# A change to a kernel

A Trainium2 kernel in raw Bass. Each change is traced through the code before it is run; then its result is given, and at the end why.

## The inputs

The reference program's inputs, by name, type and shape:

~~~text
x: float32 [64, 64, 128]
ctx_1024: float32 [64, 64, 128]
mask_BxS2_ik1: int32 [64, 64]
L0_attn_W_qkv: float32 [384, 128]
L0_attn_W_proj: float32 [128, 128]
L0_xattn_Wq: float32 [128, 128]
L0_xattn_bq: float32 [128]
L0_xattn_Wk: float32 [128, 128]
L0_xattn_bk: float32 [128]
L0_xattn_Wv: float32 [128, 128]
L0_xattn_bv: float32 [128]
L0_xattn_Wo: float32 [128, 128]
L0_xattn_bo: float32 [128]
L0_xattn_temperature: float32 [16, 1, 1]
L0_ffn_router_w: float32 [8, 128]
L0_ffn_router_b: float32 [8]
L0_ffn_gate_w: float32 [8, 512, 128]
L0_ffn_up_w: float32 [8, 512, 128]
L0_ffn_down_w: float32 [8, 128, 512]
L1_attn_Wq: float32 [128, 1024]
L1_attn_Wk: float32 [128, 1024]
L1_attn_Wv: float32 [128, 1024]
L1_attn_Wo: float32 [1024, 128]
L1_attn_bo: float32 [128]
L1_ffn_clip_x: float32 [1]
L1_ffn_clip_down: float32 [1]
L1_ffn_w_gate: float32 [352, 128]
L1_ffn_w_up: float32 [352, 128]
L1_ffn_w_down: float32 [128, 352]
~~~

## The kernel

This version passes the check below. Parts that the changes do not touch are left out, as marked.

~~~python
from contextlib import ExitStack
import numpy as np
import concourse.bass as bass
from concourse import mybir
P = 128
B, T, C = 64, 64, 128
NU = B * T // P
H = 16
D0 = C // H
EPS = 1e-5
NEG = -1e30
F32 = mybir.dt.float32
# ... lines 13 to 16 left out
AX = mybir.AxisListType
# ... lines 18 to 21 left out
    step(0, 0, prev=False, nxt=True)
# ... lines 23 to 27 left out
def run_blocks_far(eng, n_blocks, prologue, step, epilogue):
    prologue()
    step(0, 0, prev=False, nxt=2)
# ... lines 31 to 33 left out
    for blk in range(n_blocks - 3, n_blocks):
        step(blk, blk % 2, prev=True, nxt=min(2, n_blocks - 1 - blk))
    epilogue()
def wait_here(eng, sem, value, passed):
    eng.wait_ge(sem, value)
    eng.sem_inc(passed, 1)
def all_statistics(nc, dve, k, stats, mv, var_eps, stats_done, var_ready):
    for reads, write in ((k.X, lambda u: nc.vector.bn_stats(stats[:, u, :], k.X[:, u, :])),
# ... lines 42 to 45 left out
        dve.wait_ge(stats_done, 1 if reads is k.X else 2)
    nc.vector.tensor_scalar(var_eps[:], mv[:, :, 1], EPS, None, ALU.add).then_inc(var_ready, 1)
# ... lines 48 to 50 left out
def load_phase(nc, k):
    with ExitStack() as ctx:
# ... lines 53 to 58 left out
        def _(sp):
            for _, staged, name in narrowed:
                sp.dma_start(staged[:], k.d[name]).then_inc(staged_in, 16)
            sp.dma_start(k.ident[:], k.d["c_ident"]).then_inc(k.loaded, 16)
            sp.dma_start(k.ones_row[:], k.d["c_ones_row"]).then_inc(k.loaded, 16)
            sp.dma_start(k.X[:], k.d["x"].rearrange("(u r) t d -> (r t) u d", r=2)).then_inc(k.loaded, 16)
        @block.vector
        def _(dve):
            dve.wait_ge(staged_in, 16 * len(narrowed))
            for dst, staged, _ in narrowed:
                nc.vector.tensor_copy(dst[:], staged[:])
def narrow_attention_phase(nc, k, cross):
    UB = 4
    NB = NU // UB
# ... lines 73 to 84 stand in the diff
        def sb(name, shape, dt=F32):
            return ctx.enter_context(nc.sbuf_tensor(f"{n}_{name}", shape, dt))
        def ps(name, shape):
            return ctx.enter_context(nc.psum_tensor(f"{n}_{name}_ps", shape, F32))
        def sem(name):
# ... lines 90 to 108 stand in the diff
        var_eps = sb("var_eps", [P, UB])
        minus_half = sb("minus_half", [P, UB])
# ... lines 111 to 163 stand in the diff
        def ahead(blk, u, p, by):
            return (blk, u + by, p) if u + by < UB else (blk + 1, u + by - UB, 1 - p)
# ... lines 166 to 337 stand in the diff
            def evacuate_xT(nb):
                act.wait_ge(xnT_ps, nb + 1)
# ... lines 340 to 377 stand in the diff
                                     scale=1.0 if cross else float(D0) ** -0.5).then_inc(e_ready, 1)
            def evacuate_e(blk, u):
                n_ = blk * UB + u
                act.wait_ge(et_ps, n_ + 1)
                if later(blk, 1) or u >= 2:
# ... lines 383 to 414 stand in the diff
                for u in range(UB):
                    last = nc.vector.bn_stats(stats[:, u, :], k.X[:, nb * UB + u, :])
                last.then_inc(stats_done, 1)
                wait_here(dve, stats_done, nb * 2 + 1, passed)
# ... lines 419 to 422 left out
                nc.vector.tensor_scalar(var_eps[:], mv[:, :, 1], EPS, None, ALU.add).then_inc(var_ready, 1)
            def normalise(nb):
                dve.wait_ge(rstd_ready, nb + 1)
# ... lines 426 to 430 left out
                last.then_inc(xn_ready, 1)
            def subtract_max(blk, u):
                n_ = blk * UB + u
                dve.wait_ge(s_ps, n_ + 1)
                src = S_ps[u % 2][:].rearrange("p r (j t) -> p (r j) t", t=T)
                nc.vector.tensor_reduce(row_max[:, u % 2, :], src, AX.X, ALU.max).then_inc(max_done, 1)
                dve.wait_ge(max_done, n_ + 1)
# ... lines 438 to 465 stand in the diff
                dve.wait_ge(k.loaded, 3 * 16)
                statistics(0)
                normalise(0)
                dve.wait_ge(weights, 16 * N_WEIGHTS)
                if cross:
                    nc.vector.reciprocal(temp[:], temp[:]).then_inc(q_tables, 1)
# ... lines 472 to 500 stand in the diff
    F = 512
    FC = F // P
# ... lines 503 to 505 left out
        def sb(name, shape, dt=F32):
            return ctx.enter_context(nc.sbuf_tensor(f"m0_{name}", shape, dt))
# ... lines 508 to 517 left out
def router_phase(nc, k, LG, gate_w, up_w, down_w, w_loaded):
    UB = 4
    NB = NU // UB
    NE = 8
    d = k.d
    with ExitStack() as ctx:
        def sb(name, shape, dt=F32):
            return ctx.enter_context(nc.sbuf_tensor(f"r_{name}", shape, dt))
        def sem(name):
            return nc.alloc_semaphore(f"r_{name}")
# ... lines 528 to 532 left out
        minus_half = sb("minus_half", [P, NU])
        rstd = sb("rstd", [P, NU])
        xn = sb("xn", [P, 2, UB, C])
        xnT = sb("xnT", [P, 2, UB * P])
# ... lines 537 to 539 left out
        setup = sem("setup")
        stats_done = sem("stats_done")
        var_ready = sem("var_ready")
        rstd_ready = sem("rstd_ready")
        xn_ready = sem("xn_ready")
# ... lines 545 to 549 left out
        passed = sem("passed")
        block = ctx.enter_context(nc.Block())
        def later(blk, least):
            return not isinstance(blk, int) or blk >= least
# ... lines 554 to 560 left out
        def _(sp):
# ... lines 562 to 565 left out
            def body(blk, p):
                wait_here(sp, xn_ready, blk + 1, passed)
                rows = k.xn_rows[bass.ds(blk * (UB * P), UB * P), :].rearrange("(u t) c -> t u c", t=P)
                sp.dma_start(rows, xn[:, p]).then_inc(kept[p], 16)
# ... lines 570 to 573 left out
        def _(pool):
            nc.gpsimd.memset(minus_half[:], -0.5).then_inc(setup, 1)
            pool.wait_ge(setup, 1)
# ... lines 577 to 592 left out
            def transpose_x(blk, p):
                pe.wait_ge(xn_ready, blk + 1)
                if later(blk, 2):
                    pe.wait_ge(xnT_ready, blk - 1)
                for u in range(UB):
                    mm = nc.tensor.transpose(T_ps[p][:, u * P:(u + 1) * P], xn[:, p, u, :], k.ident[:])
                mm.then_inc(xnT_ps, 1)
# ... lines 600 to 609 left out
        def _(act):
            def evacuate_xT(blk, p):
                act.wait_ge(xnT_ps, blk + 1)
                if later(blk, 2):
                    act.wait_ge(l_ps, blk - 1)
                nc.scalar.activation(xnT[:, p, :], T_ps[p][:], ACT.Copy).then_inc(xnT_ready, 1)
# ... lines 616 to 642 left out
def plan_phase(nc, k, LG, experts, tokens):
# ... lines 644 to 648 left out
    with ExitStack() as ctx:
        def sb(name, shape, dt=F32):
            return ctx.enter_context(nc.sbuf_tensor(f"p_{name}", shape, dt))
        def sem(name):
            return nc.alloc_semaphore(f"p_{name}")
# ... lines 654 to 721 left out
        def _(dve):
# ... lines 723 to 747 left out
            src = 0
            reach = 1
            while reach < NU:
# ... lines 751 to 753 left out
                src, reach = 1 - src, reach * 2
# ... lines 755 to 800 left out
def expert_phase(nc, k, experts, tokens, gate_w, up_w, down_w, w_loaded, NT):
# ... lines 802 to 804 left out
    with ExitStack() as ctx:
        def sb(name, shape, dt=F32):
            return ctx.enter_context(nc.sbuf_tensor(f"e_{name}", shape, dt))
        def ps(name):
            return ctx.enter_context(nc.psum_tensor(f"e_{name}_ps", [P, 512], F32))
        def sem(name):
            return nc.alloc_semaphore(f"e_{name}")
# ... lines 812 to 819 left out
        G_ps = [ps(f"G{i}") for i in range(2)]
# ... lines 821 to 836 left out
        passed = sem("passed")
        block = ctx.enter_context(nc.Block())
        def later(t, least):
            return not isinstance(t, int) or t >= least
# ... lines 841 to 967 left out
def wide_attention_phase(nc, k):
    UB = 2
    NB = NU // UB
    BB = 2 * UB
    TOK = UB * P
    D1 = 64
    G = H // 4
# ... lines 975 to 978 left out
        def sb(name, shape, dt=F32):
            return ctx.enter_context(nc.sbuf_tensor(f"{n}_{name}", shape, dt))
        def ps(name, shape):
            return ctx.enter_context(nc.psum_tensor(f"{n}_{name}_ps", shape, F32))
        def sem(name):
            return nc.alloc_semaphore(f"{n}_{name}")
        where = sb("where", [P, 2, 2, UB], I32)
        expert_rows = sb("expert_rows", [P, 2, 2, UB, C])
        wq = sb("wq", [P, G, 2, P])
        wk = sb("wk", [P, G, 2, P])
        wv = sb("wv", [P, G, 4 * D1])
        wo = sb("wo", [P, G, 2, C])
        bo = sb("bo", [1, C])
        cos = sb("cos", [P, T])
        sin = sb("sin", [P, T])
        parity = sb("parity", [P, 2])
# ... lines 995 to 997 left out
        minus_half = sb("minus_half", [P, UB])
        rstd = sb("rstd", [P, UB])
        xn = sb("xn", [P, UB, C])
        xnT = sb("xnT", [P, 2, TOK])
# ... lines 1002 to 1006 left out
        KT = sb("KT", [P, 2, 2, TOK])
        V = sb("V", [P, 2, BB, 2, P])
        row_max = sb("row_max", [P, 2, BB])
        row_sum = sb("row_sum", [P, 2 * BB])
        rsum = sb("rsum", [P, 2, 2 * BB])
        E = sb("E", [P, 2, 512])
        ET = sb("ET", [P, 2, 512])
        OT = sb("OT", [P, 2, 2, TOK])
        Q_ps = ps("Q", [P, 512])
        K_ps = ps("K", [P, 512])
        V_ps = ps("V", [P, 512])
        S_ps = ps("S", [P, 512])
        ET_ps = ps("ET", [P, 512])
        PV_ps = ps("PV", [P, 2, 512])
        Y_ps = ps("Y", [P, 512])
        weights = sem("weights")
        setup = sem("setup")
# ... lines 1024 to 1028 left out
        rstd_ready = sem("rstd_ready")
        xn_ready = sem("xn_ready")
        xnT_ps = sem("xnT_ps")
        xnT_ready = sem("xnT_ready")
        q_ps = sem("q_ps")
        k_ps = sem("k_ps")
        v_ps = sem("v_ps")
# ... lines 1036 to 1041 left out
        v_ready = sem("v_ready")
        s_ps = sem("s_ps")
        max_done = sem("max_done")
        d_ready = sem("d_ready")
        e_ready = sem("e_ready")
        sum_done = sem("sum_done")
        rsum_ready = sem("rsum_ready")
        en_ready = sem("en_ready")
        et_ps = sem("et_ps")
        et_ready = sem("et_ready")
        pv_ps = sem("pv_ps")
        ot_ready = sem("ot_ready")
        y_ps = sem("y_ps")
        x_done = sem("x_done")
        passed = sem("passed")
        N_WEIGHTS = 8
# ... lines 1058 to 1060 left out
        def later(blk, least):
            return not isinstance(blk, int) or blk >= least
# ... lines 1063 to 1069 left out
            def power(nb):
                pool.wait_ge(var_ready, nb + 1)
                nc.gpsimd.tensor_tensor(rstd[:], var_eps[:], minus_half[:], ALU.pow).then_inc(rstd_ready, 1)
# ... lines 1073 to 1087 left out
            def normalise_e(blk, g):
                n_ = blk * G + g
                pool.wait_ge(rsum_ready, n_ + 1)
                e = E[:, g % 2, :].rearrange("p (r t) -> p r t", t=T)
                nc.gpsimd.tensor_tensor(e, e, rsum[:, g % 2, :].unsqueeze(2).broadcast_to([P, 2 * BB, T]), ALU.mult)\
                    .then_inc(en_ready, 1)
# ... lines 1094 to 1129 left out
            def transpose_x(nb, p):
                pe.wait_ge(xn_ready, nb + 1)
                if later(nb, 1):
                    pe.wait_ge(pq_ready, nb * G)
                for u in range(UB):
                    mm = nc.tensor.transpose(Q_ps[:, u * P:(u + 1) * P], xn[:, u, :], k.ident[:])
                mm.then_inc(xnT_ps, 1)
# ... lines 1137 to 1234 left out
            def evacuate_xT(nb, p):
                act.wait_ge(xnT_ps, nb + 1)
                if later(nb, 2):
                    act.wait_ge(v_ps, (nb - 1) * G)
                nc.scalar.activation(xnT[:, p, :], Q_ps[:, 0:TOK], ACT.Copy).then_inc(xnT_ready, 1)
# ... lines 1240 to 1428 left out
    UB = 4
    NB = NU // UB
    BB = 2 * UB
    TOK = UB * P
# ... lines 1433 to 1435 left out
        def sb(name, shape, dt=F32):
            return ctx.enter_context(nc.sbuf_tensor(f"{n}_{name}", shape, dt))
        def ps(name, shape):
            return ctx.enter_context(nc.psum_tensor(f"{n}_{name}_ps", shape, F32))
        def sem(name):
            return nc.alloc_semaphore(f"{n}_{name}")
        ctxT = sb("ctxT", [P, 2, TOK])
# ... lines 1443 to 1448 left out
        minus_half = sb("minus_half", [P, NU])
        rstd = sb("rstd", [P, NU])
        xn = sb("xn", [P, 2, UB, C])
        xnT = sb("xnT", [P, 2, TOK])
        row_max = sb("row_max", [P, 2, UB])
        row_sum = sb("row_sum", [P, UB])
        rsum = sb("rsum", [P, 2, UB])
        E = sb("E", [P, 2, UB, T])
        ET = sb("ET", [T, TOK])
        xT_ps = ps("xT", [P, 512])
        S_ps = [ps(f"S{i}", [P, 512]) for i in range(2)]
        ET_ps = ps("ET", [P, 512])
        PV_ps = ps("PV", [P, 512])
        loaded = sem("loaded")
        ctx_in = [sem("ctx_in0"), sem("ctx_in1")]
        setup = sem("setup")
        stats_done = sem("stats_done")
        var_ready = sem("var_ready")
        rstd_ready = sem("rstd_ready")
        xn_ready = sem("xn_ready")
        xnT_ps = sem("xnT_ps")
        xnT_ready = sem("xnT_ready")
        s_ps = sem("s_ps")
        pad_ready = sem("pad_ready")
        max_done = sem("max_done")
        sum_done = sem("sum_done")
        d_ready = sem("d_ready")
        e_ready = sem("e_ready")
        en_ready = sem("en_ready")
        et_ps = sem("et_ps")
        et_ready = sem("et_ready")
        pv_ps = sem("pv_ps")
        x_done = sem("x_done")
        passed = sem("passed")
        block = ctx.enter_context(nc.Block())
        def later(blk, least):
            return not isinstance(blk, int) or blk >= least
# ... lines 1486 to 1488 left out
            def load_ctx(nb, p):
                if later(nb, 2):
                    wait_here(sp, pv_ps, nb - 1, passed)
                sp.dma_start(ctxT[:, p, :], d["ctxT"][:, bass.ds(nb * TOK, TOK)]).then_inc(ctx_in[p], 16)
                sp.dma_start(ctxK[:, p, :, :], d["ctxK"][:, bass.ds(nb * BB, BB), :]).then_inc(ctx_in[p], 16)
# ... lines 1494 to 1507 left out
            def transpose_x(nb, p):
                pe.wait_ge(xn_ready, nb + 1)
                if later(nb, 1):
                    pe.wait_ge(xnT_ready, nb)
                for u in range(UB):
                    mm = nc.tensor.transpose(xT_ps[:, u * P:(u + 1) * P], xn[:, p, u, :], k.ident[:])
                mm.then_inc(xnT_ps, 1)
# ... lines 1515 to 1545 left out
            def prologue():
                transpose_x(0, 0)
                transpose_x(1, 1)
                pe.wait_ge(pad_ready, 1)
                scores(0, 0)
# ... lines 1551 to 1560 left out
            def evacuate_xT(nb, p):
                act.wait_ge(xnT_ps, nb + 1)
                if later(nb, 2):
                    act.wait_ge(s_ps, nb - 1)
                nc.scalar.activation(xnT[:, p, :], xT_ps[:], ACT.Copy).then_inc(xnT_ready, 1)
# ... lines 1566 to 1568 left out
            def prologue():
                evacuate_xT(0, 0)
                evacuate_xT(1, 1)
                exponentials(0, 0)
# ... lines 1573 to 1632 left out
def quantised_ffn_phase(nc, k):
    UB = 4
    NB = NU // UB
    TOK = UB * P
    I = k.d["L1_ffn_w_down"].shape[1]
    NC = (I + P - 1) // P
    ROWS = [min(P, I - c * P) for c in range(NC)]
    n = "q1"
    d = k.d
    with ExitStack() as ctx:
        def sb(name, shape, dt=F32):
            return ctx.enter_context(nc.sbuf_tensor(f"{n}_{name}", shape, dt))
        def ps(name, shape, dt=F32):
            return ctx.enter_context(nc.psum_tensor(f"{n}_{name}_ps", shape, dt))
        def sem(name):
            return nc.alloc_semaphore(f"{n}_{name}")
# ... lines 1649 to 1663 left out
        minus_half = sb("minus_half", [P, NU])
# ... lines 1665 to 1669 left out
        scale = sb("scale", [P, 2])
# ... lines 1671 to 1681 left out
        T_ps = ps("T", [P, 1024], BF16)
        G_ps = [ps(f"G{i}", [P, 512]) for i in range(2)]
# ... lines 1684 to 1686 left out
        setup = sem("setup")
        stats_done = sem("stats_done")
        var_ready = sem("var_ready")
        rstd_ready = sem("rstd_ready")
# ... lines 1691 to 1719 left out
        passed = sem("passed")
        out_d = k.out.rearrange("(u r) t d -> (r t) u d", r=2)
        block = ctx.enter_context(nc.Block())
        def later(blk, least):
            return not isinstance(blk, int) or blk >= least
# ... lines 1725 to 1811 left out
        def _(act):
# ... lines 1813 to 1823 left out
            def up(blk, p):
# ... lines 1825 to 1832 left out
                for c in range(NC):
# ... lines 1834 to 1838 left out
                    nc.scalar.activation(act_g[0:ROWS[c], r, :], G_ps[r][0:ROWS[c], :], ACT.Silu,
                                         scale=gu_scale[0:ROWS[c], c:c + 1]).then_inc(silu_ready, 1)
# ... lines 1841 to 1849 left out
        def _(dve):
# ... lines 1851 to 1954 left out
            def output(blk, p):
# ... lines 1956 to 1959 left out
                nc.vector.tensor_tensor(y3, D_ps[p][:].rearrange("p (u c) -> p u c", c=C),
                                        out_row[:].unsqueeze(1).broadcast_to([P, UB, C]), ALU.mult).then_inc(y_scaled, 1)
                dve.wait_ge(y_scaled, blk + 1)
                nc.vector.tensor_tensor(y3, y3, k.X[:, bass.ds(blk * UB, UB), :], ALU.add).then_inc(y_ready, 1)
# ... lines 1964 to 1974 left out
def decoder_kernel(nc, dram, out):
# ... lines 1976 to 1978 left out
    with ExitStack() as ctx:
        def sb(name, shape, dt=F32):
            return ctx.enter_context(nc.sbuf_tensor(name, shape, dt))
        k.X = sb("X", [P, NU, C])
        k.ident = sb("ident", [P, P])
        k.ones_row = sb("ones_row", [1, 512])
        k.causal_queries = sb("causal_queries", [P, P], BF16)
        k.causal_keys = sb("causal_keys", [P, 512], BF16)
# ... lines 1987 to 1990 left out
        k.xn_rows = nc.dram_tensor("xn_rows", (NU * P, C), F32, kind="Internal").ap()
# ... lines 1992 to 1994 left out
        run_phase(nc, narrow_attention_phase, k, cross=False)
        run_phase(nc, narrow_attention_phase, k, cross=True)
# ... lines 1997 to 2000 left out
def constants():
# ... lines 2002 to 2004 left out
    return {
# ... lines 2006 to 2008 left out
        "c_rank": np.tile(8.0 - np.arange(8, dtype=np.float32), (P, 1)),
        "c_tile_no": np.tile(np.arange(2 * NU + 8, dtype=np.float32), (P, 1)),
        "c_row_no": np.tile(np.arange(P, dtype=np.float32), (P, 1)),
        "c_token_no": (np.arange(NU)[None, None, :] * P + np.arange(P)[:, None, None]).astype(np.float32),
        "c_of_batch": (np.arange(P)[None, :] // T == np.arange(2)[:, None]).astype(np.float32),
        "c_ones_row": np.ones((1, 512), np.float32),
        "c_causal_queries": np.tile(np.eye(T), (2, 2)).astype(np.float32),
# ... lines 2016 to 2022 stand in the diff
def laid_out(inputs):
    a = {name: np.asarray(v) for name, v in inputs.items()}
    f = {"x": a["x"], "ctxT": a["ctx_1024"].reshape(B * T, C).T,
         "ctxK": a["ctx_1024"].transpose(1, 0, 2), "mask": a["mask_BxS2_ik1"].reshape(NU, 2, T).transpose(1, 0, 2).reshape(2, NU * T)}
    for n in ("w_gate", "w_up", "w_down"):
        f[f"L1_ffn_{n}"] = a[f"L1_ffn_{n}"]
    f["L1_ffn_clips"] = np.broadcast_to(np.stack([a["L1_ffn_clip_x"], a["L1_ffn_clip_down"]], 1), (P, 2))
    qkv = a["L0_attn_W_qkv"]
# ... lines 2031 to 2042 stand in the diff
    for n in ("gate_w", "up_w"):
        f[f"L0_ffn_{n}"] = a[f"L0_ffn_{n}"].transpose(2, 0, 1).reshape(C, -1)
    f["L0_ffn_down_w"] = a["L0_ffn_down_w"].reshape(8, C, 4, P).transpose(3, 0, 2, 1).reshape(P, -1)
    for n in "qk":
        f[f"L1_attn_w{n}"] = a[f"L1_attn_W{n}"].reshape(C, 4, 4, 32, 2).transpose(0, 1, 4, 2, 3).reshape(C, 4, 2, P)
# ... lines 2048 to 2064 left out
~~~

## The check

Each version is built for the chip and then run in the instruction-level simulator with its race detector on. The run must end, and the outputs must be finite and agree with the reference within bounds. A version can fail by a data race, a semaphore race, a deadlock, NaN or inf, wrong values, a read of memory that it has not written, or a refusal by the build. The simulator fills memory that was never written with NaN and refuses most reads of bytes that still belong to an earlier tile.

## Change 1, to the kernel above

~~~diff
--- before.py
+++ after.py
@@ -73,12 +73,9 @@
     BB = 2 * UB
     TOK = UB * P
     HALF = H // 2
-    PAIRS = HALF // 2
-    QUADS = H // 4
-    ROWS = 2 * H // 2
-    POOL_ROWS = 8
+    PAIRS = H // 2
     LAG = 2
-    QW = 2 * 2 * D0
+    VW = 2 * D0 + 2
     n = "x0" if cross else "a0"
     d = k.d
     with ExitStack() as ctx:
@@ -90,19 +87,17 @@
             return nc.alloc_semaphore(f"{n}_{name}")
         wq = sb("wq", [P, C])
         wk = sb("wk", [P, C])
-        wv = sb("wv", [P, C])
+        wv = sb("wv", [P, 2, C // 2])
         wo = sb("wo", [P, C])
-        wo_of = sb("wo_of", [P, 2, C])
-        parity = sb("parity", [P, 2])
         bq = sb("bq", [P, 1])
         bk = sb("bk", [P, 1])
-        bv = sb("bv", [1, C])
+        bv = sb("bv", [P, 1])
         bo = sb("bo", [1, C])
+        bias_row = sb("bias_row", [P, C])
         temp = sb("temp", [P, 1])
         qscale = sb("qscale", [P, 1])
+        qbias = sb("qbias", [P, 1])
         of_head = sb("of_head", [P, HALF])
-        q_factor = sb("q_factor", [P, HALF])
-        q_offset = sb("q_offset", [P, HALF])
         ctxT = sb("ctxT", [P, 2, TOK])
         stats = sb("stats", [P, UB, 6])
         mv = sb("mv", [P, UB, 2])
@@ -111,53 +106,57 @@
         rstd = sb("rstd", [P, UB])
         xn = sb("xn", [P, UB, C])
         xnT = sb("xnT", [P, TOK])
-        QX = sb("QX", [P, 2, BB, HALF * T])
-        KT = sb("KT", [P, 2, TOK])
-        V = sb("V", [P, 2, BB, QUADS * (P + QW)])
-        row_max = sb("row_max", [P, 2, ROWS])
-        E = sb("E", [P, 2, ROWS * T])
-        ET = sb("ET", [P, 2, ROWS * T])
-        row_sum = sb("row_sum", [P, ROWS])
-        rsum = sb("rsum", [P, 2, ROWS])
-        OT = sb("OT", [P, 2, 2, TOK])
+        QT = sb("QT", [P, 2, TOK])
+        KT = sb("KT", [P, TOK])
+        KX = sb("KX", [P, 2, BB, HALF * T])
+        VB = sb("VB", [P, 2, BB * PAIRS, VW])
+        row_max = sb("row_max", [P, 2, H])
+        E = sb("E", [P, 2, H * T])
+        ET = sb("ET", [P, 2, PAIRS * P])
+        rsum = sb("rsum", [P, H])
+        O = sb("O", [P, 2, UB, C])
+        OT = sb("OT", [P, TOK])
         S_ps = [ps(f"S{i}", [P, 2, 512]) for i in range(2)]
-        ET_ps = ps("ET", [P, 2 * 512])
+        ET_ps = ps("ET", [P, PAIRS * P])
         PV_ps = ps("PV", [P, 512])
         G_ps = ps("G", [P, 512])
         weights = sem("weights")
         ctx_in = [sem("ctx_in0"), sem("ctx_in1")]
-        setup = sem("setup")
-        wo_split = sem("wo_split")
+        half_set = sem("half_set")
+        v_zeroed = sem("v_zeroed")
+        v_framed = sem("v_framed")
         stats_done = sem("stats_done")
-        max_done = sem("max_done")
-        sum_done = sem("sum_done")
-        q_tables = sem("q_tables")
         var_ready = sem("var_ready")
         rstd_ready = sem("rstd_ready")
+        q_tables = sem("q_tables")
+        bias_ps = sem("bias_ps")
+        bias_ready = sem("bias_ready")
         xn_ready = sem("xn_ready")
+        x_biased = sem("x_biased")
         xnT_ps = sem("xnT_ps")
         xnT_ready = sem("xnT_ready")
+        k_ps = sem("k_ps")
         q_ps = sem("q_ps")
-        k_ps = sem("k_ps")
         v_ps = sem("v_ps")
-        qx_ready = sem("qx_ready")
         kT_ready = sem("kT_ready")
+        kx_ready = sem("kx_ready")
+        qT_ready = sem("qT_ready")
         v_ready = sem("v_ready")
         s_ps = sem("s_ps")
+        max_done = sem("max_done")
         d_ready = sem("d_ready")
         e_ready = sem("e_ready")
-        rsum_ready = sem("rsum_ready")
-        en_ready = sem("en_ready")
-        en_dve = sem("en_dve")
         et_ps = sem("et_ps")
         et_ready = sem("et_ready")
         pv_ps = sem("pv_ps")
-        ot_ready = sem("ot_ready")
+        rsum_ready = sem("rsum_ready")
+        o_ready = sem("o_ready")
+        oT_ps = sem("oT_ps")
+        oT_ready = sem("oT_ready")
         y_ps = sem("y_ps")
         x_done = sem("x_done")
         passed = sem("passed")
-        N_WEIGHTS = 11 if cross else 6
-        Q_TABLES = 4 if cross else 0
+        N_WEIGHTS = 10 if cross else 5
         block = ctx.enter_context(nc.Block())
         def later(number, least):
             return not isinstance(number, int) or number >= least
@@ -166,172 +165,189 @@
         @block.sync
         def _(sp):
             w = "L0_xattn_" if cross else "L0_attn_"
-            names = [(wq, w + "wqT"), (wk, w + "wkT"), (wv, w + "wvT"), (wo, w + "woT"), (of_head, "c_of_head"),
-                     (parity, "c_narrow_parity")]
+            names = [(wk, w + "wkT"), (wq, w + "wqT"), (of_head, "c_of_head"), (wo, w + "woT")]
             if cross:
                 names += [(t, w + name) for t, name in ((bq, "bq"), (bk, "bk"), (bv, "bv"), (bo, "bo"), (temp, "temp"))]
             for dst, name in names:
                 sp.dma_start(dst[:], d[name]).then_inc(weights, 16)
+            sp.dma_start(wv[:], d[w + "wvT"]).then_inc(weights, 16)
             def load_ctx(nb, p):
                 if cross:
                     sp.dma_start(ctxT[:, p, :], d["ctxT"][:, bass.ds(nb * TOK, TOK)]).then_inc(ctx_in[p], 16)
+            def prologue():
+                load_ctx(0, 0)
+                load_ctx(1, 1)
             def step(blk, p, prev, nxt):
-                if nxt and cross:
-                    if prev:
-                        wait_here(sp, v_ps, blk, passed)
-                    load_ctx(blk + 1, 1 - p)
-            run_blocks_far(sp, NB, lambda: load_ctx(0, 0), step, lambda: None)
+                if nxt == 2 and cross:
+                    wait_here(sp, v_ps, blk + 1, passed)
+                    load_ctx(blk + 2, p)
+            run_blocks_far(sp, NB, prologue, step, lambda: None)
         @block.gpsimd
         def _(pool):
             def power(nb):
                 pool.wait_ge(var_ready, nb + 1)
                 nc.gpsimd.tensor_tensor(rstd[:], var_eps[:], minus_half[:], ALU.pow).then_inc(rstd_ready, 1)
-            def normalise_e(blk, u):
-                pool.wait_ge(rsum_ready, blk * UB + u + 1)
-                e = E[:, u % 2, 0:POOL_ROWS * T].rearrange("p (r t) -> p r t", t=T)
-                r = rsum[:, u % 2, 0:POOL_ROWS].unsqueeze(2).broadcast_to([P, POOL_ROWS, T])
-                nc.gpsimd.tensor_tensor(e, e, r, ALU.mult).then_inc(en_ready, 1)
+            def spread_k(nb, p):
+                if later(nb, 2):
+                    pool.wait_ge(s_ps, (nb - 1) * UB)
+                wait_here(pool, kT_ready, nb + 1, passed)
+                src = KT[:].rearrange("c (b t) -> c b t", t=T)
+                for h in range(HALF):
+                    last = nc.gpsimd.tensor_scalar(KX[:, p, :, h * T:(h + 1) * T], src, of_head[:, h:h + 1], 1.0,
+                                                   ALU.mult, ALU.mult)
+                last.then_inc(kx_ready, 1)
+            def add_bias(blk):
+                if cross:
+                    pool.wait_ge(xn_ready, blk + 1)
+                    x = k.X[:, bass.ds(blk * UB, UB), :]
+                    nc.gpsimd.tensor_tensor(x, x, bias_row[:].unsqueeze(1).broadcast_to([P, UB, C]), ALU.add)\
+                        .then_inc(x_biased, 1)
             def prologue():
-                nc.gpsimd.memset(minus_half[:], -0.5).then_inc(setup, 1)
-                pool.wait_ge(setup, 1)
+                nc.gpsimd.memset(minus_half[:], -0.5).then_inc(half_set, 1)
+                pool.wait_ge(half_set, 1)
                 power(0)
-                pool.wait_ge(rstd_ready, 1)
-                nc.gpsimd.memset(V[:], 0.0).then_inc(setup, 1)
-                pool.wait_ge(setup, 2)
+                nc.gpsimd.memset(VB[:], 0.0).then_inc(v_zeroed, 1)
+                pool.wait_ge(v_zeroed, 1)
+                for r in range(2):
+                    one = VB[64 * r:64 * r + 64, :, :, 2 * D0 + r:2 * D0 + r + 1]
+                    nc.gpsimd.memset(one, 1.0).then_inc(v_framed, 1)
+                pool.wait_ge(weights, 16 * N_WEIGHTS)
+                spread_k(0, 0)
                 power(1)
-                normalise_e(0, 0)
-                normalise_e(0, 1)
+                if cross:
+                    pool.wait_ge(bias_ready, 1)
             def step(blk, p, prev, nxt):
-                for u in range(UB):
-                    if u + LAG < UB or nxt:
-                        normalise_e(*ahead(blk, u, p, LAG)[:2])
-                    if u == 2 and nxt == 2:
-                        power(blk + 2)
+                if nxt == 2:
+                    power(blk + 2)
+                if nxt:
+                    spread_k(blk + 1, 1 - p)
+                add_bias(blk)
             run_blocks_far(pool, NB, prologue, step, lambda: None)
         @block.tensor
         def _(pe):
             def transpose_x(nb):
                 pe.wait_ge(xn_ready, nb + 1)
-                if later(nb, 1):
-                    pe.wait_ge(v_ready, nb)
                 for u in range(UB):
                     mm = nc.tensor.transpose(G_ps[:, u * P:(u + 1) * P], xn[:, u, :], k.ident[:])
                 mm.then_inc(xnT_ps, 1)
-            def project_q(nb):
+            def project_k(nb, p):
                 pe.wait_ge(xnT_ready, nb + 1)
-                nc.tensor.matmul(G_ps[:], wq[:], xnT[:], start=True, stop=True).then_inc(q_ps, 1)
-            def project_k(nb, p):
                 if cross:
                     pe.wait_ge(ctx_in[p], (nb // 2 + 1) * 16)
-                pe.wait_ge(qx_ready, nb + 1)
                 src = ctxT[:, p, :] if cross else xnT[:]
                 nc.tensor.matmul(G_ps[:], wk[:], src, start=True, stop=True).then_inc(k_ps, 1)
+            def project_q(nb):
+                pe.wait_ge(kT_ready, nb + 1)
+                nc.tensor.matmul(G_ps[:], wq[:], xnT[:], start=True, stop=True).then_inc(q_ps, 1)
             def project_v(nb, p):
-                pe.wait_ge(kT_ready, nb + 1)
-                for u in range(UB):
-                    src = ctxT[:, p, u * P:(u + 1) * P] if cross else xnT[:, u * P:(u + 1) * P]
-                    out = G_ps[:, u * P:(u + 1) * P]
-                    mm = nc.tensor.matmul(out, src, wv[:], start=True, stop=not cross)
-                    if cross:
-                        mm = nc.tensor.matmul(out, k.ones_row[0:1, 0:P], bv[:], start=False, stop=True)
+                pe.wait_ge(qT_ready, nb + 1)
+                for ub in range(BB):
+                    tok = slice(ub * T, (ub + 1) * T)
+                    src = ctxT[:, p, tok] if cross else xnT[:, tok]
+                    for r in range(2):
+                        mm = nc.tensor.matmul(G_ps[64 * r:64 * r + 64, ub * T:(ub + 1) * T], src, wv[:, r, :],
+                                              start=True, stop=True)
                 mm.then_inc(v_ps, 1)
-            def scores(blk, u, p, b):
+            def scores(blk, u, p):
                 n_ = blk * UB + u
-                if u == 0 and b == 0:
-                    pe.wait_ge(qx_ready, blk + 1)
-                    pe.wait_ge(kT_ready, blk + 1)
-                if b == 0 and (later(blk, 1) or u >= 2):
-                    pe.wait_ge(d_ready, n_ - 1)
+                if u == 0:
+                    pe.wait_ge(kx_ready, blk + 1)
+                    pe.wait_ge(qT_ready, blk + 1)
+                if later(blk, 1) or u >= 2:
+                    wait_here(pe, d_ready, n_ - 1, passed)
+                bank = S_ps[u % 2]
                 rows = [slice(64 * r, 64 * r + 64) for r in range(2)]
-                bank = [S_ps[u % 2][:, r, :] for r in range(2)]
-                if not cross and b == 0:
+                if not cross:
+                    for b in range(2):
+                        for r in range(2):
+                            nc.tensor.matmul(bank[rows[b], r, :], k.causal_queries[rows[r], 0:T], k.causal_keys[rows[r], :],
+                                             start=True, stop=False)
+                for b in range(2):
                     for r in range(2):
-                        nc.tensor.matmul(bank[r], k.causal_queries[rows[r], :], k.causal_keys[rows[r], :],
-                                         start=True, stop=False)
-                for j in range(PAIRS):
-                    for r in range(2):
-                        at = (b * PAIRS + j) * T
-                        token = (2 * u + b) * T
-                        mm = nc.tensor.matmul(bank[r][:, at:at + T],
-                                              QX[rows[r], p, 2 * u + b, 2 * j * T:2 * (j + 1) * T],
-                                              KT[rows[r], p, token:token + T], start=cross,
-                                              stop=cross or (b == 1 and j == PAIRS - 1))
-                if b == 1:
-                    mm.then_inc(s_ps, 1)
+                        at = 2 * u + b
+                        mm = nc.tensor.matmul(bank[rows[b], r, :], QT[rows[r], p, at * T:(at + 1) * T],
+                                              KX[rows[r], p, at, :], start=cross, stop=True)
+                mm.then_inc(s_ps, 1)
             def transpose_e(blk, u):
                 n_ = blk * UB + u
-                pe.wait_ge(en_ready, n_ + 1)
-                pe.wait_ge(en_dve, n_ + 1)
+                pe.wait_ge(e_ready, n_ + 1)
                 if later(n_, 1):
                     pe.wait_ge(et_ready, n_)
-                for b in range(2):
-                    for j in range(QUADS):
-                        at = (b * QUADS + j) * P
-                        src = (j // 2 * 2 + b) * 256 + j % 2 * P
-                        mm = nc.tensor.transpose(ET_ps[:, at:at + P], E[:, u % 2, src:src + P], k.ident[:])
+                for j in range(PAIRS):
+                    mm = nc.tensor.transpose(ET_ps[:, j * P:(j + 1) * P], E[:, u % 2, j * P:(j + 1) * P], k.ident[:])
                 mm.then_inc(et_ps, 1)
-            def weigh_values(blk, u, p, b):
+            def weigh_values(blk, u, p):
                 n_ = blk * UB + u
-                if b == 0:
-                    if u == 0:
-                        pe.wait_ge(v_ready, blk + 1)
-                    pe.wait_ge(et_ready, n_ + 1)
-                    if later(n_, 1):
-                        pe.wait_ge(ot_ready, n_)
-                for j in range(QUADS):
-                    at = b * QUADS + j
-                    mm = nc.tensor.matmul(PV_ps[:, b * P:(b + 1) * P], V[:, p, 2 * u + b, j * P:(j + 1) * P],
-                                          ET[:, u % 2, at * P:(at + 1) * P], start=(j == 0), stop=(j == QUADS - 1))
-                if b == 1:
-                    mm.then_inc(pv_ps, 1)
-            def project_o(blk, p):
-                pe.wait_ge(ot_ready, (blk + 1) * UB)
-                for u in range(UB):
-                    out = G_ps[:, u * P:(u + 1) * P]
-                    for h in range(2):
-                        mm = nc.tensor.matmul(out, OT[:, p, h, u * P:(u + 1) * P], wo_of[:, h, :], start=(h == 0),
-                                              stop=(h == 1 and not cross))
-                    if cross:
-                        mm = nc.tensor.matmul(out, k.ones_row[0:1, 0:P], bo[:], start=False, stop=True)
+                if u == 0:
+                    pe.wait_ge(v_ready, blk + 1)
+                pe.wait_ge(et_ready, n_ + 1)
+                if later(n_, 1):
+                    pe.wait_ge(o_ready, n_)
+                for j in range(PAIRS):
+                    for b in range(2):
+                        mm = nc.tensor.matmul(PV_ps[64 * b:64 * b + 64, j * VW:(j + 1) * VW],
+                                              ET[:, u % 2, j * P + b * T:j * P + (b + 1) * T],
+                                              VB[:, p, (2 * u + b) * PAIRS + j, :], start=True, stop=True)
+                mm.then_inc(pv_ps, 1)
+            def turn_o(blk, p):
+                pe.wait_ge(o_ready, (blk + 1) * UB)
+                for u in range(UB):
+                    mm = nc.tensor.transpose(G_ps[:, u * P:(u + 1) * P], O[:, p, u, :], k.ident[:])
+                mm.then_inc(oT_ps, 1)
+            def project_o(blk):
+                pe.wait_ge(oT_ready, blk + 1)
+                for u in range(UB):
+                    mm = nc.tensor.matmul(G_ps[:, u * P:(u + 1) * P], OT[:, u * P:(u + 1) * P], wo[:], start=True, stop=True)
                 mm.then_inc(y_ps, 1)
             def prologue():
                 pe.wait_ge(k.loaded, 3 * 16)
+                pe.wait_ge(weights, 16 * N_WEIGHTS)
+                if cross:
+                    nc.tensor.matmul(PV_ps[:, 0:C], bv[:, 0:1].broadcast_to([P, P]), wo[:], start=True, stop=False)
+                    nc.tensor.matmul(PV_ps[:, 0:C], k.ones_row[0:1, 0:P], bo[:], start=False, stop=True).then_inc(bias_ps, 1)
                 transpose_x(0)
-                pe.wait_ge(weights, 16 * N_WEIGHTS)
+                project_k(0, 0)
                 project_q(0)
-                project_k(0, 0)
                 project_v(0, 0)
                 for u in range(LAG):
-                    for b in range(2):
-                        scores(0, u, 0, b)
+                    scores(0, u, 0)
+                pe.wait_ge(v_ready, 1)
+                transpose_x(1)
+                project_k(1, 1)
                 transpose_e(0, 0)
-                pe.wait_ge(wo_split, 2)
+                if cross:
+                    pe.wait_ge(bias_ready, 1)
             def step(blk, p, prev, nxt):
                 for u in range(UB):
                     if u + LAG < UB or nxt:
-                        scores(*ahead(blk, u, p, LAG), 0)
-                    weigh_values(blk, u, p, 0)
-                    if u + LAG < UB or nxt:
-                        scores(*ahead(blk, u, p, LAG), 1)
-                    if u == 3 and prev:
-                        pe.wait_ge(x_done, blk)
+                        scores(*ahead(blk, u, p, LAG))
+                    if u == 0 and nxt:
+                        project_q(blk + 1)
+                    if u == 1 and prev:
+                        if nxt:
+                            pe.wait_ge(v_ready, blk + 2)
+                        else:
+                            pe.wait_ge(x_done, blk - 1)
+                        turn_o(blk - 1, 1 - p)
+                    if u == 3 and nxt == 2:
+                        if prev:
+                            pe.wait_ge(x_done, blk)
+                        else:
+                            pe.wait_ge(v_ready, blk + 2)
+                        transpose_x(blk + 2)
                     if u + 1 < UB or nxt:
                         transpose_e(*ahead(blk, u, p, 1)[:2])
+                    weigh_values(blk, u, p)
                     if u == 0 and nxt:
-                        transpose_x(blk + 1)
-                    if u == 1 and nxt:
-                        project_k(blk + 1, 1 - p)
-                    weigh_values(blk, u, p, 1)
-                    if u == 0 and nxt:
-                        project_q(blk + 1)
-                    if u == 1 and nxt:
                         project_v(blk + 1, 1 - p)
-                    if u == 2 and prev:
-                        if nxt:
-                            pe.wait_ge(v_ready, blk + 2)
-                        project_o(blk - 1, 1 - p)
+                    if u == 1 and prev:
+                        project_o(blk - 1)
+                    if u == 3 and nxt == 2:
+                        project_k(blk + 2, p)
             def epilogue():
-                project_o(NB - 1, (NB - 1) % 2)
+                pe.wait_ge(x_done, NB - 1)
+                turn_o(NB - 1, (NB - 1) % 2)
+                project_o(NB - 1)
             run_blocks_far(pe, NB, prologue, step, epilogue)
         @block.scalar
         def _(act):
@@ -340,38 +356,37 @@
                 if later(nb, 1):
                     act.wait_ge(v_ps, nb)
                 nc.scalar.activation(xnT[:], G_ps[:], ACT.Copy).then_inc(xnT_ready, 1)
-            def spread_q(nb, p):
+            def evacuate_k(nb):
+                act.wait_ge(k_ps, nb + 1)
+                if later(nb, 1):
+                    act.wait_ge(kx_ready, nb)
+                if cross:
+                    nc.scalar.activation(KT[:], G_ps[:], ACT.Identity, bias=bk[:, 0:1]).then_inc(kT_ready, 1)
+                else:
+                    nc.scalar.activation(KT[:], G_ps[:], ACT.Copy).then_inc(kT_ready, 1)
+            def evacuate_q(nb, p):
                 act.wait_ge(q_ps, nb + 1)
                 if later(nb, 2):
                     act.wait_ge(s_ps, (nb - 1) * UB)
-                src = G_ps[:].rearrange("c (b t) -> c b t", t=T)
-                for h in range(HALF):
-                    dst = QX[:, p, :, h * T:(h + 1) * T]
-                    if cross:
-                        last = nc.scalar.activation(dst, src, ACT.Identity, bias=q_offset[:, h:h + 1],
-                                                    scale=q_factor[:, h:h + 1])
-                    else:
-                        last = nc.scalar.activation(dst, src, ACT.Copy, scale=of_head[:, h:h + 1])
-                last.then_inc(qx_ready, 1)
-            def evacuate_k(nb, p):
-                act.wait_ge(k_ps, nb + 1)
-                if later(nb, 2):
-                    act.wait_ge(s_ps, (nb - 1) * UB)
                 if cross:
-                    nc.scalar.activation(KT[:, p, :], G_ps[:], ACT.Identity, bias=bk[:, 0:1]).then_inc(kT_ready, 1)
+                    nc.scalar.activation(QT[:, p, :], G_ps[:], ACT.Identity, bias=qbias[:, 0:1], scale=qscale[:, 0:1])\
+                        .then_inc(qT_ready, 1)
                 else:
-                    nc.scalar.activation(KT[:, p, :], G_ps[:], ACT.Copy).then_inc(kT_ready, 1)
+                    nc.scalar.activation(QT[:, p, :], G_ps[:], ACT.Copy).then_inc(qT_ready, 1)
             def evacuate_v(nb, p):
                 act.wait_ge(v_ps, nb + 1)
                 if later(nb, 2):
                     act.wait_ge(pv_ps, (nb - 1) * UB)
-                src = G_ps[:].rearrange("p (u j r e) -> p u j r e", u=UB, j=QUADS, r=2)
-                dst = V[:, p].rearrange("p (u r) (j e) -> p u r j e", r=2, j=QUADS)
                 for r in range(2):
-                    for j in range(2):
-                        last = nc.scalar.activation(dst[64 * j:64 * j + 64, :, r, :, 2 * D0 * j:2 * D0 * (j + 1)],
-                                                    src[64 * r:64 * r + 64, :, :, j, :], ACT.Copy)
+                    half = slice(64 * r, 64 * r + 64)
+                    last = nc.scalar.activation(VB[half, p, :, D0 * r:D0 * (r + 1)],
+                                                G_ps[half, :].rearrange("p (g e) -> p g e", e=D0), ACT.Copy)
                 last.then_inc(v_ready, 1)
+            def evacuate_oT(blk):
+                act.wait_ge(oT_ps, blk + 1)
+                if later(blk, 1):
+                    act.wait_ge(y_ps, blk)
+                nc.scalar.activation(OT[:], G_ps[:], ACT.Copy).then_inc(oT_ready, 1)
             def exponentials(blk, u):
                 act.wait_ge(d_ready, blk * UB + u + 1)
                 nc.scalar.activation(E[:, u % 2, :], E[:, u % 2, :], ACT.Exp,
@@ -383,32 +398,39 @@
                     act.wait_ge(pv_ps, n_ - 1)
                 nc.scalar.activation(ET[:, u % 2, :], ET_ps[:], ACT.Copy).then_inc(et_ready, 1)
             def prologue():
-                evacuate_xT(0)
                 act.wait_ge(weights, 16 * N_WEIGHTS)
                 if cross:
-                    act.wait_ge(q_tables, Q_TABLES)
-                spread_q(0, 0)
-                evacuate_k(0, 0)
-                act.wait_ge(setup, 2)
+                    act.wait_ge(bias_ps, 1)
+                    nc.scalar.activation(bias_row[:], PV_ps[:, 0:C], ACT.Copy).then_inc(bias_ready, 1)
+                evacuate_xT(0)
+                evacuate_k(0)
+                if cross:
+                    act.wait_ge(q_tables, 3)
+                evacuate_q(0, 0)
+                act.wait_ge(v_framed, 2)
                 evacuate_v(0, 0)
+                evacuate_xT(1)
+                evacuate_k(1)
                 for u in range(LAG):
                     exponentials(0, u)
                 evacuate_e(0, 0)
             def step(blk, p, prev, nxt):
                 for u in range(UB):
+                    if u == 0 and nxt:
+                        evacuate_q(blk + 1, 1 - p)
+                    if u == 1 and prev:
+                        evacuate_oT(blk - 1)
+                    if u == 3 and nxt == 2:
+                        evacuate_xT(blk + 2)
                     if u + 1 < UB or nxt:
                         evacuate_e(*ahead(blk, u, p, 1)[:2])
-                    if u == 0 and nxt:
-                        evacuate_xT(blk + 1)
-                    if u == 1 and nxt:
-                        evacuate_k(blk + 1, 1 - p)
                     if u + LAG < UB or nxt:
                         exponentials(*ahead(blk, u, p, LAG)[:2])
                     if u == 0 and nxt:
-                        spread_q(blk + 1, 1 - p)
-                    if u == 1 and nxt:
                         evacuate_v(blk + 1, 1 - p)
-            run_blocks_far(act, NB, prologue, step, lambda: None)
+                    if u == 3 and nxt == 2:
+                        evacuate_k(blk + 2)
+            run_blocks_far(act, NB, prologue, step, lambda: evacuate_oT(NB - 1))
         @block.vector
         def _(dve):
             def statistics(nb):
@@ -438,28 +460,24 @@
                 if later(blk, 1) or u >= 2:
                     dve.wait_ge(et_ps, n_ - 1)
                 nc.vector.tensor_tensor(E[:, u % 2, :].rearrange("p (j t) -> p j t", t=T), src,
-                                        row_max[:, u % 2, :].unsqueeze(2).broadcast_to([P, ROWS, T]),
+                                        row_max[:, u % 2, :].unsqueeze(2).broadcast_to([P, H, T]),
                                         ALU.subtract).then_inc(d_ready, 1)
-            def sums(blk, u):
+            def normalise_o(blk, u, p):
                 n_ = blk * UB + u
-                dve.wait_ge(e_ready, n_ + 1)
-                nc.vector.tensor_reduce(row_sum[:], E[:, u % 2, :].rearrange("p (r t) -> p r t", t=T), AX.X, ALU.add)\
-                    .then_inc(sum_done, 1)
-                dve.wait_ge(sum_done, n_ + 1)
-                if later(blk, 1) or u >= 2:
-                    dve.wait_ge(en_ready, n_ - 1)
-                nc.vector.reciprocal(rsum[:, u % 2, :], row_sum[:]).then_inc(rsum_ready, 1)
+                dve.wait_ge(pv_ps, n_ + 1)
+                pv = PV_ps[:, 0:PAIRS * VW].rearrange("p (j w) -> p j w", w=VW)
+                nc.vector.reciprocal(rsum[:].rearrange("p (j r) -> p j r", r=2), pv[:, :, 2 * D0:VW]).then_inc(rsum_ready, 1)
                 dve.wait_ge(rsum_ready, n_ + 1)
-                e = E[:, u % 2, POOL_ROWS * T:].rearrange("p (r t) -> p r t", t=T)
-                r = rsum[:, u % 2, POOL_ROWS:].unsqueeze(2).broadcast_to([P, ROWS - POOL_ROWS, T])
-                nc.vector.tensor_tensor(e, e, r, ALU.mult).then_inc(en_dve, 1)
-            def evacuate_o(blk, u, p):
-                dve.wait_ge(pv_ps, blk * UB + u + 1)
-                dst = OT[:, p, :, u * P:(u + 1) * P].rearrange("c h (b t) -> c b h t", b=2)
-                src = PV_ps[:, 0:2 * P].rearrange("c (b h t) -> c b h t", b=2, h=2)
-                nc.vector.tensor_copy(dst, src).then_inc(ot_ready, 1)
+                if u == 0 and later(blk, 2):
+                    dve.wait_ge(oT_ps, blk - 1)
+                nc.vector.tensor_tensor(O[:, p, u, :].rearrange("p (j r e) -> p j r e", j=PAIRS, r=2),
+                                        pv[:, :, 0:2 * D0].rearrange("p j (r e) -> p j r e", r=2),
+                                        rsum[:].rearrange("p (j r) -> p j r", r=2).unsqueeze(3)
+                                        .broadcast_to([P, PAIRS, 2, D0]), ALU.mult).then_inc(o_ready, 1)
             def add_residual(blk):
                 dve.wait_ge(y_ps, blk + 1)
+                if cross:
+                    dve.wait_ge(x_biased, blk + 1)
                 x = k.X[:, bass.ds(blk * UB, UB), :]
                 nc.vector.tensor_tensor(x, G_ps[:].rearrange("p (u c) -> p u c", u=UB), x, ALU.add).then_inc(x_done, 1)
             def prologue():
@@ -472,29 +490,22 @@
                     dve.wait_ge(q_tables, 1)
                     nc.vector.tensor_scalar(qscale[:], temp[:], float(D0) ** -0.5, None, ALU.mult).then_inc(q_tables, 1)
                     dve.wait_ge(q_tables, 2)
-                    nc.vector.tensor_scalar(q_factor[:], of_head[:], qscale[:, 0:1], None, ALU.mult).then_inc(q_tables, 1)
-                    dve.wait_ge(q_tables, 3)
-                    nc.vector.tensor_scalar(q_offset[:], q_factor[:], bq[:, 0:1], None, ALU.mult).then_inc(q_tables, 1)
-                for h in range(2):
-                    nc.vector.tensor_scalar(wo_of[:, h, :], wo[:], parity[:, h:h + 1], None, ALU.mult).then_inc(wo_split, 1)
+                    nc.vector.tensor_scalar(qbias[:], bq[:], qscale[:, 0:1], None, ALU.mult).then_inc(q_tables, 1)
                 statistics(1)
-                subtract_max(0, 0)
-                sums(0, 0)
-                subtract_max(0, 1)
-                sums(0, 1)
+                normalise(1)
+                for u in range(LAG):
+                    subtract_max(0, u)
             def step(blk, p, prev, nxt):
                 for u in range(UB):
-                    if u == 0 and nxt:
-                        normalise(blk + 1)
-                    if u == 3 and prev:
+                    if u == 2 and prev:
                         add_residual(blk - 1)
+                    if u == 2 and nxt == 2:
+                        normalise(blk + 2)
                     if u + LAG < UB or nxt:
                         subtract_max(*ahead(blk, u, p, LAG)[:2])
-                    evacuate_o(blk, u, p)
-                    if u + LAG < UB or nxt:
-                        sums(*ahead(blk, u, p, LAG)[:2])
-                    if u == 2 and nxt == 2:
+                    if u == 0 and nxt == 2:
                         statistics(blk + 2)
+                    normalise_o(blk, u, p)
             run_blocks_far(dve, NB, prologue, step, lambda: add_residual(NB - 1))
 def mixture_phases(nc, k):
     NE = 8
@@ -2016,7 +2027,6 @@
         "c_causal_keys": np.tile(np.where(t[None, :] > t[:, None], NEG, 0.0), (2, 8)).astype(np.float32),
         "c_cos": np.tile(np.cos(angle), (4, 1)).astype(np.float32),
         "c_sin": np.tile(np.sin(angle), (4, 1)).astype(np.float32),
-        "c_narrow_parity": (np.arange(P)[:, None] // D0 % 2 == np.arange(2)[None, :]).astype(np.float32),
         "c_of_head": (np.arange(P)[:, None] % 64 // D0 == np.arange(H // 2)[None, :]).astype(np.float32),
         "c_parity": (np.arange(P)[:, None] // 32 % 2 == np.arange(2)[None, :]).astype(np.float32),
     }
@@ -2031,12 +2041,13 @@
     for i, n in enumerate("qkv"):
         f[f"L0_attn_w{n}T"] = qkv[i * C:(i + 1) * C].T
         f[f"L0_xattn_w{n}T"] = a[f"L0_xattn_W{n}"].T
+    for n in ("L0_attn_wvT", "L0_xattn_wvT"):
+        f[n] = f[n].reshape(C, H // 2, 2, D0).transpose(0, 2, 1, 3).reshape(C, 2, C // 2)
     f["L0_attn_woT"] = a["L0_attn_W_proj"].T
     f["L0_xattn_woT"] = a["L0_xattn_Wo"].T
-    for n in ("bq", "bk"):
+    for n in ("bq", "bk", "bv"):
         f[f"L0_xattn_{n}"] = a[f"L0_xattn_{n}"].reshape(C, 1)
-    for n in ("bv", "bo"):
-        f[f"L0_xattn_{n}"] = a[f"L0_xattn_{n}"].reshape(1, C)
+    f["L0_xattn_bo"] = a["L0_xattn_bo"].reshape(1, C)
     f["L0_xattn_temp"] = np.repeat(a["L0_xattn_temperature"].reshape(H), D0).reshape(C, 1)
     f["L0_ffn_router_w"] = a["L0_ffn_router_w"].T
     f["L0_ffn_router_b"] = np.tile(a["L0_ffn_router_b"].reshape(1, 8), (1, 4))
~~~

### Trace

1. Hunks in order.
- Constants: PAIRS=8, VW=18.
- Buffers: `wv` [P,2,64], `bv` [P,1]; new `bias_row`, `qbias`.
- New QT, KX, VB, O; KT, OT and rsum become single; semaphores renamed, 33 to 37; N_WEIGHTS 10/5.
- SP: weight list; ctx loaded two blocks ahead. Pool: `spread_k`, `add_bias`, VB framing. PE: reordered projections, new scores and PV, `turn_o`, bias matmuls.
- ACT: new evacuations, prologue and step.
- DVE: `normalise_o`, `qbias`, new step order.
- Host: parity constant removed, `wvT` and `bv` laid out anew.

2. Counts. Self-attention issues 4+1=5 weight DMAs and cross issues 4+5+1=10, matching N_WEIGHTS. `q_tables` gets 3 increments and ACT waits 3. `v_framed` gets 2 and ACT waits 2. PSUM takes S 2×2, ET 2 (1024 fp32), PV 1, G 1, so 8 banks. KX is the size of the old QX, and VB at 9216 B replaces a far larger V. Semaphore release in `run_phase` is left out. NB=8: nxt is 2 for blocks 0 to 5, 1 for block 6, 0 for block 7.

3. ctxT. Can `load_ctx(blk + 2, p)` overwrite a slot still read? `wait_here(sp, v_ps, blk + 1, passed)` means `project_v(blk)` is done, and `project_k(blk)` precedes it; matmuls complete in program order. Block 2 waits `ctx_in[0]` 32 and block 7 waits `ctx_in[1]` 64, each with one DMA in flight per slot.

4. G_ps chain.
- Prologue: transpose_x(0), K waits `xnT_ready` 1, Q waits `kT_ready` 1, V waits `qT_ready` 1, then `pe.wait_ge(v_ready, 1)`, transpose_x(1), K(1) waits `xnT_ready` 2.
- Step 0: Q(1) waits `kT_ready` 2, V(1) waits `qT_ready` 2, u=3 waits `v_ready` 2.
- Step 3: `turn_o(2)` waits `v_ready` 5, `project_o(2)` waits `oT_ready` 3, transpose_x(5) waits `x_done` 3, the `add_residual(2)` read.
- Step 7: the last user was `project_o(5)`, and `x_done` 6 is waited. The epilogue waits `x_done` 7.

The wait removed from `transpose_x` is replaced at every call after the first, so each write follows its reader.

5. SBUF reuse.
- xnT: `act.wait_ge(v_ps, nb)` covers Q and V of nb-1.
- KT: `act.wait_ge(kx_ready, nb)`.
- KX and QT slots: `s_ps` (nb-1)·4, which for nb=2 is 4, all scores of block 0.
- VB: `pv_ps` (nb-1)·4.
- O: `oT_ps` blk-1, which is `turn_o(blk-2)`. OT: `y_ps` blk.
- rsum: the reciprocal of item n+1 waits `pv_ps` n+2, which needs `o_ready` n+1, the multiply that read rsum.
- PV_ps: `o_ready` n_, and `pe.wait_ge(bias_ready, 1)` for the bias row.

6. xn. `normalise(1)` moved into the prologue; can it overwrite xn under transpose_x(0)? Lines 426 to 430 are left out, but the printed chain suffices. It waits `rstd_ready` 2, and `power(1)` stands behind `wait_here(pool, kT_ready, 1)`, which follows those transposes. For `normalise(blk + 2)`, DVE has already waited `pv_ps` of (blk,1), issued after transpose_x(blk+1). The dropped `pool.wait_ge(rstd_ready, 1)` is covered: `var_ready` 2 comes after `normalise(0)` waited `rstd_ready` 1.

7. X. `add_bias(blk)` waits `xn_ready` blk+1, after the statistics and normalisation reads on DVE's strict FIFO queue. `add_residual` waits `x_biased` blk+1. Pool waits `bias_ready` before its first step, so `bias_row` is written.

8. Is there a cycle? The prologue runs kT(0), spread_k(0), power(1), normalise(1), transpose_x(1), K(1), evacuate_k(1), exponentials, transpose_e(0,0). `subtract_max` needs only scores already issued. In step blk:
- Pool's `power(blk + 2)` needs statistics at DVE u=0, behind `s_ps` of (blk,2), PE's first act.
- `spread_k(blk + 1)` needs kT from the previous step and feeds scores at PE u=2.
- ACT u=0 needs `q_ps`, issued before transpose_e. ACT u=1 needs `oT_ps`, whose `v_ready` came at the end of ACT u=0.
- ACT u=3 needs `xnT_ps`, whose `x_done` and `xn_ready` come at DVE u=2 from `y_ps` of PE u=1.

Every wait points backwards.

9. Scores. The output `bank[rows[b], r, :]` is QT[64r.., tokens 2u+b]ᵀ·KX, and `c_of_head` keeps channels of head 8r+h in column block h. Partitions hold (batch b, query) and columns hold (head, key), 16 heads. `causal_queries[rows[r], 0:T]` is an identity and the keys give NEG where key exceeds query. Four groups open with `start=True`: do they clear one another? The Trainium skill, "PSUM — Partial Sum Buffer", says the clear covers one bank on the quadrants written. The pairs (b,r) differ in bank or quadrants. Each bank is fed by one row tile only, and that page allows different column tiles into one bank.

10. Values. `wv[:, r, :]` has columns (j,e) of head 2j+r. G column ub·64+j·8+e becomes g=ub·8+j, stored at `VB[half, p, g, 8r:8r+8]`. The remaining columns hold zero, with ones at column 16 (partitions 0 to 63) and 17 (64 to 127). Transposing E block j gives partitions (head 2j+r', key) and columns (b, query). The product yields 8+8 outputs and two sums, at PV columns up to 144, all written on both halves. Each sum is at least 1 after the max is subtracted, so the reciprocal is finite. O column j·16+r·8+e is the channel of head 2j+r, matching `woT`. Softmax rows sum to 1, so bv·Woᵀ+bo added once is exact. QT = qscale·G + bq·qscale equals the old scaling.

11. Legality. Pool touches SBUF only. The `normalise_o` multiply has one PSUM input. Output partitions start at 0 or 64, and the widest matmul output is 512 columns. The VB ones are written after `pool.wait_ge(v_zeroed, 1)`. `bv[:, 0:1].broadcast_to([P, P])` is a stationary operand with column step 0. The Trainium skill, "SBUF — State Buffer", treats later dims as element steps, and step 0 stays inside the row; whether the builder accepts it for fp32 weights, the Trainium skill does not say.

12. Weighing. No race, cycle, unwritten read or wrong index follows from the printed lines. What remains open is a possible refusal of the step-0 weights or of four more semaphores per phase, neither shown by the code. The riskiest new access is `turn_o(6)` writing G_ps in the last step, closed by `pe.wait_ge(x_done, blk - 1)`. The version is expected to pass.

Verdict before the run: it passes the check (chance of passing: 70 in 100).

### Result

The version failed with a data race.

~~~text
RaceCondition: Serialization hazard (Pool instruction with Q7 core 0 writing SBUF partitions 64-79 then Pool instruction with Q7 core 4 writing SBUF partitions 64-79): the earlier instruction is Pool instruction #10 and engine Pool is only synchronized with Pool instructions through #8 when the current instruction issues; two Q7 cores both reading, or both writing, the same 16 SBUF partitions at the same time can corrupt data and hang the Pool engine (seen on trn2 hardware). Make the Pool engine wait for the earlier instruction's completion before it issues the current one.
Earlier instruction:
I-116 :  PL Memset out=[dt.float32@a0_VB_set+147473:[[2304, 64], [18, 128]]] mode=Const constant=1065353216  update:S[a0_v_framed]++1
Current instruction:
I-120 :  PL TensorScalarPtr out=[dt.float32@a0_KX_set:[[8192, 128], [512, 8], [1, 64]]] in=[dt.float32@a0_KT_set:[[512, 128], [1, 512]], dt.float32@a0_of_head_set:[[8, 128], [1, 1]], 1] op0=AluOpType.mult reverse0=False op1=AluOpType.mult reverse1=False apply_transpose=False is_tensor_scalar_addr=False is_scalar_tensor_tensor=False is_tensor_tensor_scan=False negate_second_output=False 
~~~

## Trying a fix

The message names Pool instruction #10, the `Memset` of 1.0 that updates `a0_v_framed`, and I-120, the first `TensorScalarPtr` of `spread_k(0, 0)` writing `KX`. For r=1 the memset starts at partition 64. Q7 cores are counted from the operand's start partition, so its core 0 writes partitions 64-79, which core 4 writes in the 128-partition `KX` instruction. The framing loop is new. Pool's wait on `v_zeroed` reaches only the zeroing memset, #8; neither `weights` nor `kT_ready` depends on the ones. A repair must have Pool wait for both framing memsets before any 128-partition Pool instruction. `v_framed` at 2 right after the loop does that once, also for `power(1)`. The two memsets cover disjoint partitions and need no wait between them; the other printed Pool compute operands in this phase start at partition 0.

~~~diff
--- before.py
+++ after.py
@@ -212,4 +212,5 @@
                     one = VB[64 * r:64 * r + 64, :, :, 2 * D0 + r:2 * D0 + r + 1]
                     nc.gpsimd.memset(one, 1.0).then_inc(v_framed, 1)
+                pool.wait_ge(v_framed, 2)
                 pool.wait_ge(weights, 16 * N_WEIGHTS)
                 spread_k(0, 0)
~~~

Both framing memsets are issued before Pool reaches the wait, so the count of 2 is always met and no cycle arises. ACT's own wait for 2 is unaffected, since nothing increments the semaphore later. All later Pool operations in this phase follow the wait and share one core mapping. The remaining risk is a fault that the early stop hid, in the new step order, the cross bias path or the values; the trace's reuse and index steps show none. Chance of passing: 85 in 100.

The patched version passed the check.

The run confirms that one Pool wait for `v_framed` at 2 suffices; the patched version was not run on a chip. It cures the fault. The cause's "must have Pool wait for both framing memsets" is too strong: the `r = 0` memset puts cores 0 to 3 on partitions 0 to 63, as a 128-partition instruction does. The patch gives up only the overlap of the ones with what Pool does next.

## Why change 1 failed

The rule comes from the message: two Q7 cores must not both read, or both write, the same 16 SBUF partitions at once; here the two writes go to different tensors, `VB` and `KX`. The Trainium skill, "GPSIMD Engine Reference", agrees that consecutive Pool instructions are no barrier between cores. Before the change the prologue's memsets covered all 128 partitions and Pool waited on `setup` after each. The message reports corruption and hangs on trn2.

The trace in hindsight. Step 11 reached the lines and looked only backwards: "The VB ones are written after `pool.wait_ge(v_zeroed, 1)`." Step 2 noted "`v_framed` gets 2 and ACT waits 2" without asking whether Pool itself waits. Steps 6 and 8 followed Pool from there into `spread_k(0)`, but only for reuse and cycles; no step asked whether the memsets had completed by then. Step 12's "No race, cycle, unwritten read or wrong index follows from the printed lines" is false.

Once it is known that the cores are counted from the operand's start partition, the printed code was enough: a start at partition 64, then a write of all 128 partitions, with no Pool wait between them that depends on the ones.

The counts hold on recount: 33 to 37 semaphores, 10 and 5 weights, 8 banks, 9216 B. The doubts of steps 11 and 12, the step-0 `bv` weights and the extra semaphores, stand unchanged in the patched version, which passed, so neither was refused.

To carry over. When a change makes two GpSimd compute instructions start at different partitions, so that different cores both read or both write the same 16 partitions, in any tensors, check that the Pool queue waits for the earlier one's completion before it issues the later one. A wait by another engine does not count unless Pool's own waits depend on it.
